# Reworked in-place operand sums, residual accumulation and weight-sum scheduling in the Strassen-style projections of the cross-attention kernel

A Trainium2 kernel in Tile, reviewed for correctness before it was run.

## The reference

~~~python
import numpy as np
import jax
import jax.numpy as jnp
def _softmax(x, axis=-1):
    return jax.nn.softmax(x, axis=axis)
def _gelu(x):
    return jax.nn.gelu(x, approximate=True)
def _silu(x):
    return jax.nn.silu(x)
def _sigmoid(x):
    return jax.nn.sigmoid(x)
def _layernorm(x, axis=-1, eps=1e-05):
    m = jnp.mean(x, axis=axis, keepdims=True)
    v = jnp.var(x, axis=axis, keepdims=True)
    return (x - m) / jnp.sqrt(v + eps)
def _scatter_add(tgt, idx, src, axis=0):
    return tgt.at[idx].add(src)
def _segment_sum(src, seg, n):
    return jax.ops.segment_sum(src, seg, n)
kernel_name = 'mk_xattn_seq_d1_seqx_r4_d89dcf'
def setup_inputs(seed: int=0):
    np.random.seed(seed)
    _w = jnp.asarray
    def _rec_inputs():
        import jax
        import jax.numpy as jnp
        _rk = jax.random.key(seed)
        x = -0.000125 + 0.9999 * jax.random.normal(jax.random.fold_in(_rk, 1), (8, 256, 1024), jnp.float32)
        _lenS = 256 - jax.random.randint(jax.random.fold_in(_rk, 7), (8,), 0, max(1, 256 // 4) + 1, jnp.int32)
        _lenS2 = 256 - jax.random.randint(jax.random.fold_in(_rk, 8), (8,), 0, max(1, 256 // 4) + 1, jnp.int32)
        _ctx_4096P = jax.random.normal(jax.random.fold_in(_rk, 11), (8, 16, 1024), jnp.float32)
        _ctx_4096c = jax.random.dirichlet(jax.random.fold_in(_rk, 511), 0.3 * jnp.ones((16,), jnp.float32), (8, 256))
        _ctx_4096t = jnp.einsum('bsk,bkd->bsd', _ctx_4096c, _ctx_4096P)
        _ctx_4096t = _ctx_4096t * jax.lax.rsqrt(jnp.mean(jnp.square(_ctx_4096t)) + 1e-12) * 0.953939
        ctx_4096 = 0.000227908 + 0.99994 * (_ctx_4096t + 0.3 * jax.random.normal(jax.random.fold_in(_rk, 611), (8, 256, 1024), jnp.float32))
        _validS = jnp.arange(256)[None, :] < _lenS[:, None]
        _validS2 = jnp.arange(256)[None, :] < _lenS2[:, None]
        _causal = jnp.tril(jnp.ones((256, 256), dtype=bool))
        mask_BxS2_bf1 = jnp.ones((8, 256), dtype=bool)
        return (x, ctx_4096, mask_BxS2_bf1)
    x, ctx_4096, mask_BxS2_bf1 = _rec_inputs()
    def _L0_xattn_setup():
        import jax, jax.numpy as jnp
        import numpy as np
        HIDDEN = 1024
        HEADS = 32
        HEAD_DIM = HIDDEN // HEADS
        LN_EPS = 1e-05
        def _split_heads(x):
            B, S, _ = x.shape
            return x.reshape(B, S, HEADS, HEAD_DIM).transpose(0, 2, 1, 3)
        key = jax.random.key(seed)
        ks = jax.random.split(key, 7)
        B, S, SLOTS = (2, 1024, 128)
        hidden_states = jax.random.normal(ks[0], (B, S, HIDDEN), dtype=jnp.float32)
        memory_keys = jax.random.normal(ks[1], (B, SLOTS, HIDDEN), dtype=jnp.float32)
        memory_values = jax.random.normal(ks[2], (B, SLOTS, HIDDEN), dtype=jnp.float32)
        attention_mask = jnp.ones((B, SLOTS), dtype=jnp.bool_)
        Wq = jax.random.normal(ks[3], (HIDDEN, HIDDEN), dtype=jnp.float32) / np.sqrt(HIDDEN)
        Wout = jax.random.normal(ks[4], (HIDDEN, HIDDEN), dtype=jnp.float32) / np.sqrt(HIDDEN)
        ln_gamma = jnp.ones((HIDDEN,), dtype=jnp.float32)
        ln_beta = jnp.zeros((HIDDEN,), dtype=jnp.float32)
        return dict(hidden_states=hidden_states, memory_keys=memory_keys, memory_values=memory_values, attention_mask=attention_mask, Wq=Wq, Wout=Wout, ln_gamma=ln_gamma, ln_beta=ln_beta)
    _L0_xattn_all = _L0_xattn_setup()
    _L0_xattn_in = {k: v for k, v in _L0_xattn_all.items() if k in ('Wq', 'Wout', 'ln_gamma', 'ln_beta')}
    del _L0_xattn_all
    return {'x': x, 'ctx_4096': ctx_4096, 'mask_BxS2_bf1': mask_BxS2_bf1, 'L0_xattn_Wq': _L0_xattn_in['Wq'], 'L0_xattn_Wout': _L0_xattn_in['Wout'], 'L0_xattn_ln_gamma': _L0_xattn_in['ln_gamma'], 'L0_xattn_ln_beta': _L0_xattn_in['ln_beta']}
def reference(x, ctx_4096, mask_BxS2_bf1, L0_xattn_Wq, L0_xattn_Wout, L0_xattn_ln_gamma, L0_xattn_ln_beta):
    import jax
    import jax.numpy as jnp
    def _L0_xattn_ref(hidden_states, memory_keys, memory_values, attention_mask, Wq, Wout, ln_gamma, ln_beta):
        import jax, jax.numpy as jnp
        import numpy as np
        HIDDEN = 1024
        HEADS = 32
        HEAD_DIM = HIDDEN // HEADS
        LN_EPS = 1e-05
        def _split_heads(x):
            B, S, _ = x.shape
            return x.reshape(B, S, HEADS, HEAD_DIM).transpose(0, 2, 1, 3)
        residual = hidden_states
        mu = jnp.mean(hidden_states, axis=-1, keepdims=True)
        var = jnp.var(hidden_states, axis=-1, keepdims=True)
        x = (hidden_states - mu) * jax.lax.rsqrt(var + LN_EPS) * ln_gamma + ln_beta
        Q = _split_heads(x @ Wq.T)
        K = _split_heads(memory_keys)
        V = _split_heads(memory_values)
        scale = HEAD_DIM ** (-0.5)
        scores = jnp.einsum('bhsd,bhtd->bhst', Q, K) * scale
        mask = attention_mask[:, None, None, :]
        scores = jnp.where(mask, scores, -jnp.inf)
        probs = jax.nn.softmax(scores, axis=-1)
        attn = jnp.einsum('bhst,bhtd->bhsd', probs, V)
        B, _, S, _ = attn.shape
        attn = attn.transpose(0, 2, 1, 3).reshape(B, S, HIDDEN)
        out = attn @ Wout.T
        return residual + out
    x = _L0_xattn_ref(x, ctx_4096, ctx_4096, mask_BxS2_bf1, L0_xattn_Wq, L0_xattn_Wout, L0_xattn_ln_gamma, L0_xattn_ln_beta)
    return x
_drawn_inputs = setup_inputs
def setup_inputs(seed=0):
    import zlib
    import numpy as np
    out = dict(_drawn_inputs(seed))
    spreads = {'L0_xattn_ln_gamma': (1.0, 0.2), 'L0_xattn_ln_beta': (0.0, 0.362)}
    factors = {}
    for name, (base, spread) in spreads.items():
        noise = np.random.default_rng([zlib.crc32(name.encode()), seed]).standard_normal(out[name].shape)
        drawn = base * np.exp(spread * noise) if base else spread * noise
        out[name] = jnp.asarray(drawn.astype(out[name].dtype))
    for name, factor in factors.items():
        out[name] = (out[name] * factor).astype(out[name].dtype)
    return out
~~~

## The kernel before

This version passed the check below.

~~~python
import math
from contextlib import ExitStack
from functools import partial
import concourse.bass as bass
import concourse.tile as tile
from concourse import mybir
from concourse.bass import ds, ts
from concourse.masks import make_identity
from concourse._compat import with_exitstack
F32 = mybir.dt.float32
U8 = mybir.dt.uint8
AF = mybir.ActivationFunctionType
ALU = mybir.AluOpType
P = 128
HEADS = 32
LN_EPS = 1e-5
MASKED = 3.0e38
NO_SCORE = 1.0e38
@with_exitstack
def xattn_kernel(
    ctx: ExitStack,
    tc: tile.TileContext,
    x: bass.AP,
    kv: bass.AP,
    mask: bass.AP,
    wq_: bass.AP,
    woT: bass.AP,
    gamma: bass.AP,
    beta: bass.AP,
    out: bass.AP,
):
    nc = tc.nc
    B, S, D = x.shape
    T = mask.shape[2]
    HD = D // HEADS
    NC = D // P
    NQ = NC
    NH = P // HD
    NS = S // P
    NT = T // P
    NO = D // 512
    K = 32
    NA = P // K
    NI = T // (2 * K)
    assert NH == 4 and NS == 2 and NT == 2 and S == 256 and T == 256 and NA == 4
    NEG_SCALE = -1.0 / math.sqrt(HD)
    N = B * NQ
    const = ctx.enter_context(tc.tile_pool(name="const", bufs=1))
    xp = ctx.enter_context(tc.tile_pool(name="xp", bufs=2))
    rp = ctx.enter_context(tc.tile_pool(name="rp", bufs=3))
    lnp = ctx.enter_context(tc.tile_pool(name="lnp", bufs=2))
    kp = ctx.enter_context(tc.tile_pool(name="kp", bufs=2))
    vp = ctx.enter_context(tc.tile_pool(name="vp", bufs=2))
    atp = ctx.enter_context(tc.tile_pool(name="atp", bufs=3))
    ep = ctx.enter_context(tc.tile_pool(name="ep", bufs=4))
    ptp = ctx.enter_context(tc.tile_pool(name="ptp", bufs=3))
    asp = ctx.enter_context(tc.tile_pool(name="asp", bufs=2))
    up = ctx.enter_context(tc.tile_pool(name="up", bufs=1))
    sm = ctx.enter_context(tc.tile_pool(name="sm", bufs=8))
    dram = ctx.enter_context(tc.tile_pool(name="dram", bufs=1, space=bass.MemoryType.DRAM))
    PS = bass.MemoryType.PSUM
    ps_s = ctx.enter_context(tc.tile_pool(name="ps_s", bufs=4, space=PS))
    ps_v = ctx.enter_context(tc.tile_pool(name="ps_v", bufs=2, space=PS))
    ps_q = ctx.enter_context(tc.tile_pool(name="ps_q", bufs=1, space=PS))
    ps_o = ctx.enter_context(tc.tile_pool(name="ps_o", bufs=1, space=PS))
    ident = const.tile([P, P], F32, tag="ident", name="ident")
    make_identity(nc, ident)
    mhalf = const.tile([P, NS], F32, tag="mhalf", name="mhalf")
    nc.gpsimd.memset(mhalf, -0.5)
    ctx.enter_context(tc.manual_schedule())
    busy = ps_s.tile([P, P], F32, tag="sc", name="busy")
    for _ in range(32):
        nc.tensor.transpose(busy, ident, ident)
    xs, ks, vs, rs = {}, {}, {}, {}
    def load_x(b, s, h=None):
        if b not in xs:
            xs[b] = xp.tile([P, NS, D], F32, tag="x", name=f"x_{b}")
        cols = ds(0, D) if h is None else ts(h, 512)
        nc.sync.dma_start(xs[b][:, s, cols], x[b, ts(s, P), cols])
    def load_k(n):
        b, g = divmod(n, NQ)
        ks[n] = kp.tile([P, 2, T], F32, tag="k", name=f"k_{n}")
        nc.sync.dma_start(
            ks[n], kv[b, g // 2, :, : 2 * T].rearrange("p (g t) -> p g t", g=2)
        )
    def load_v(n):
        b, g = divmod(n, NQ)
        vs[n] = vp.tile([P, NI, 2 * P], F32, tag="v", name=f"v_{n}")
        nc.sync.dma_start(
            vs[n], kv[b, g // 2, :, 2 * T :].rearrange("p (i v) -> p i v", i=NI)
        )
    def load_res(b, s, h):
        rs[b, s, h] = rp.tile([P, 512], F32, tag="r", name=f"r_{b}_{s}_{h}")
        nc.sync.dma_start(rs[b, s, h], x[b, ts(s, P), ts(h, 512)])
    gam = const.tile([P, NC], F32, tag="gam", name="gam")
    bet = const.tile([P, NC], F32, tag="bet", name="bet")
    gs = const.tile([P, NC], F32, tag="gs", name="gs")
    qa = const.tile([P, NQ, S + 1], F32, tag="qa", name="qa")
    wq = const.tile([P, NC, NC, P], F32, tag="wq", name="wq")
    NK = NC // 2
    ring = const.tile([P, NK, NK, P], F32, tag="ring", name="ring")
    sums_x = const.tile([P, 2, NK, NA, K], F32, tag="sx", name="sx")
    kept = {
        name: dram.tile([P, NK, NK * P], F32, tag=name, name=f"kept_{name}")
        for name in ("T1", "B11", "T3")
    }
    wo = const.tile([P, 7, NK, 512], F32, tag="wo", name="wo")
    B11, B21, B22, T1, T2, T3, T4 = range(7)
    B12 = T1
    def load_wq(o):
        nc.sync.dma_start(wq[:, o], wq_[o])
    def load_wo(which, pair):
        k, h = {B11: (0, 0), B21: (1, 0), B12: (0, 1), B22: (1, 1)}[which]
        rows = woT[ds((NK * k + 2 * pair) * P, 2 * P), ts(h, 512)]
        nc.sync.dma_start(
            wo[:, which, ts(pair, 2)], rows.rearrange("(c p) q -> p c q", c=2)
        )
    def sum_wo(which, c):
        a, b, op = {
            T3: (B22, B12, ALU.subtract), T2: (T3, B11, ALU.add),
            T4: (B21, T2, ALU.subtract), T1: (B12, B11, ALU.subtract),
        }[which]
        nc.gpsimd.tensor_tensor(wo[:, which, c], wo[:, a, c], wo[:, b, c], op)
    mks = {}
    def load_mask(b):
        mks[b] = sm.tile([P, T], U8, tag="mk", name=f"mk_{b}", bufs=2)
        nc.sync.dma_start(mks[b], mask[:, b].to_broadcast([P, T]))
    nc.scalar.dma_start(gam, gamma)
    nc.scalar.dma_start(bet, beta)
    for s in range(NS):
        for h in range(2):
            load_x(0, s, h)
    load_wq(0)
    load_k(0)
    load_mask(0)
    load_x(1, 0)
    load_wq(1)
    load_x(1, 1)
    for o in range(2, 5):
        load_wq(o)
    load_k(2)
    load_v(0)
    for o in range(5, 8):
        load_wq(o)
    xnTs, mvs, rstds = {}, {}, {}
    sts = {}
    def ln_stats(b, s, parts=range(3)):
        if s == 0 and 0 in parts:
            mvs[b] = sm.tile([P, NS, 2], F32, tag="mv", name=f"mv_{b}", bufs=2)
            rstds[b] = sm.tile([P, NS], F32, tag="rstd", name=f"rstd_{b}", bufs=2)
        if 0 in parts:
            sts[b, s] = sm.tile([P, 2, 6], F32, tag="st", name=f"st_{b}_{s}", bufs=2)
        for h in range(2):
            if h in parts:
                nc.vector.bn_stats(sts[b, s][:, h, :], xs[b][:, s, ts(h, 512)])
        if 2 not in parts:
            return
        nc.vector.bn_aggr(mvs[b][:, s, :], sts[b, s].rearrange("p h k -> p (h k)"))
        ve = sm.tile([P, 1], F32, tag="ve", name=f"ve_{b}_{s}", bufs=2)
        nc.vector.tensor_scalar(ve, mvs[b][:, s, 1:2], LN_EPS, None, ALU.add)
        nc.gpsimd.tensor_tensor(rstds[b][:, s : s + 1], ve, mhalf[:, :1], ALU.pow)
    def ln_norm(b, s, engine):
        if engine is nc.scalar:
            shift = sm.tile([P, 1], F32, tag="shift", name=f"shift_{b}_{s}", bufs=2)
            nc.gpsimd.tensor_scalar(
                shift, mvs[b][:, s, 0:1], rstds[b][:, s : s + 1], -1.0, ALU.mult, ALU.mult
            )
            engine.activation(
                xs[b][:, s, :], xs[b][:, s, :], AF.Identity,
                bias=shift, scale=rstds[b][:, s : s + 1],
            )
            return
        engine.tensor_scalar(
            xs[b][:, s, :], xs[b][:, s, :], mvs[b][:, s, 0:1], rstds[b][:, s : s + 1],
            ALU.subtract, ALU.mult,
        )
    xnT0 = lnp.tile([P, NC, S + 1], F32, tag="xnT", name="xnT_0")
    xnTs[0] = lambda c: xnT0[:, c, :]
    px0 = {}
    def transpose_x0(s):
        for g in range(2):
            px0[s, g] = ps_v.tile([P, NC // 2, P], F32, tag="pv", name=f"px0_{s}_{g}")
            for i in range(NC // 2):
                nc.tensor.transpose(
                    px0[s, g][:, i, :], xs[0][:, s, ts(NC // 2 * g + i, P)], ident
                )
    def copy_x0(s, c, engine):
        to, pt = xnT0[:, c, ts(s, P)], px0[s, c // (NC // 2)][:, c % (NC // 2), :]
        g, b = gam[:, c : c + 1], bet[:, c : c + 1]
        if engine is nc.scalar:
            nc.scalar.activation(to, pt, AF.Identity, bias=b, scale=g)
        else:
            nc.vector.tensor_scalar(to, pt, g, b, ALU.mult, ALU.add)
    def first_q(s, chunks=range(NC)):
        if s == 0:
            pqs[0] = ps_q.tile([P, 512], F32, tag="pq", name="pq_0")
        cols = ds(0, P) if s == 0 else ds(P, P + 1)
        for c in chunks:
            nc.tensor.matmul(
                pqs[0][:, cols], wq[:, 0, c, :], xnT0[:, c, cols],
                start=(c == chunks[0]), stop=(c == chunks[-1]),
            )
        nc.scalar.activation(qa[:, 0, cols], pqs[0][:, cols], AF.Copy, scale=NEG_SCALE)
    xes, px1 = {}, {}
    def transpose_x1(p):
        if p == 0:
            tile_ = lnp.tile([P, NC * (S + 1)], F32, tag="xnT", name="xnT_1")
            px1["to"] = tile_[:, : NC * S].rearrange("p (c t) -> p c t", c=NC)
            xnTs[1] = lambda c: px1["to"][:, c, :]
        pt = px1[p] = ps_v.tile([P, 2, S], F32, tag="pv", name=f"px1_{p}")
        for i in range(2):
            for s in range(NS):
                nc.tensor.transpose(pt[:, i, ts(s, P)], xs[1][:, s, ts(2 * p + i, P)], ident)
    def copy_x1(p):
        nc.scalar.copy(px1["to"][:, ts(p, 2), :], px1.pop(p))
    def blocks_x(b, s):
        if s == 0:
            xes[b] = xp.tile([P, NA, NC, NS, K], F32, tag="x", name=f"xe_{b}")
        nc.vector.transpose(
            xes[b][:, :, :, s, :],
            xs[b][:, s, :].rearrange("p (c q k) -> p q c k", c=NC, q=NA),
        )
    def move_x(b, part):
        if 0 in part:
            tile_ = lnp.tile([P, NC * (S + 1)], F32, tag="xnT", name=f"xnT_{b}")
            xnT = tile_[:, : NC * S].rearrange(
                "p (a c s k) -> p a c s k", a=NA, c=NC, s=NS
            )
            to_move[b] = xnT
            xnTs[b] = lambda c: xnT[:, :, c, :, :]
        for i in part:
            a, q = i % NA, (i + i // NA) % NA
            nc.sync.dma_start(to_move[b][ts(q, K), a], xes[b][ts(a, K), q])
    to_move, pqs = {}, {}
    def make_q(n, second=False, chunks=range(NC)):
        b, o = divmod(n, NQ)
        if chunks[0] == 0:
            if second:
                bank = ps_o.tile([P, 512], F32, tag="po", name=f"pq_{n}")
            else:
                bank = ps_q.tile([P, 512], F32, tag="pq", name=f"pq_{n}")
            pqs[n] = bank[:, : S + 1] if b == 0 else bank[:, :S]
        for c in chunks:
            nc.tensor.matmul(
                pqs[n], wq[:, o, c, :], xnTs[b](c), start=(c == 0), stop=(c == NC - 1),
            )
    def copy_q(n):
        b, o = divmod(n, NQ)
        if b == 0:
            nc.scalar.activation(qa[:, o], pqs.pop(n), AF.Copy, scale=NEG_SCALE)
        elif b == 1:
            nc.scalar.activation(
                qa[:, o, :S], pqs.pop(n), AF.Identity, bias=qa[:, o, S : S + 1],
            )
        else:
            nc.scalar.activation(
                qa[:, o, :S].rearrange("p (s a k) -> p a s k", s=NS, a=NA),
                pqs.pop(n).rearrange("p (a s k) -> p a s k", s=NS, a=NA),
                AF.Identity, bias=qa[:, o, S : S + 1],
            )
    def fold(o):
        nc.gpsimd.tensor_tensor(
            wq[:, o], wq[:, o], gs.unsqueeze(2).to_broadcast([P, NC, P]), ALU.mult
        )
    SPLIT = 3
    SOON, LATE = 0, NK
    W_AT = {"B12": (SOON, 0), "B22": (SOON, NK), "B11": (LATE, 0), "B21": (LATE, NK),
            "T2": (SOON, 0), "T3": (SOON, 0), "T4": (LATE, 0)}
    def weights(name, o):
        if name == "ring":
            return ring[:, o]
        first, k = W_AT[name]
        return wq[:, first + o, ds(k, NK)]
    def sum_wq(to, o):
        to, a, b, op = {
            "T1": ("ring", "B12", "B11", ALU.subtract), "T3": ("T3", "B22", "B12", ALU.subtract),
            "T2": ("T2", "T3", "B11", ALU.add), "T4": ("T4", "B21", "T2", ALU.subtract),
        }[to]
        nc.gpsimd.tensor_tensor(weights(to, o), weights(a, o), weights(b, o), op)
    def keep_wq(name, half):
        pair = ts(half, 2)
        if name == "T1":
            nc.sync.dma_start(kept[name][:, pair], ring[:, pair].rearrange("p o c q -> p o (c q)"))
        else:
            first, k = W_AT[name]
            nc.sync.dma_start(
                kept[name][:, pair].rearrange("p o (c q) -> p o c q", c=NK),
                wq[:, ds(first + 2 * half, 2), ds(k, NK)],
            )
    def load_ring(name, half):
        pair = ts(half, 2)
        nc.sync.dma_start(ring[:, pair].rearrange("p o c q -> p o (c q)"), kept[name][:, pair])
    Q_PRODUCTS = (
        ("S1", "ring", True), ("S4", "B22", False), ("A11", "ring", True), ("S2", "T2", False),
        ("S3", "ring", False), ("A22", "T4", False), ("A12", "B21", True),
    )
    def x_part(b, name):
        if name in ("S1", "S3"):
            return sums_x[:, 0]
        if name == "S2":
            return sums_x[:, 1]
        s, k = {"A11": (0, 0), "A12": (0, 1), "A21": (1, 0), "A22": (1, 1), "S4": (1, 0),
                "P1": (0, 0)}[name]
        return to_move[b][:, :, ts(k, NK), s, :].rearrange("p a c k -> p c a k")
    def sum_x(b, name):
        one, two, op = {
            "S1": ("A21", "A22", ALU.add), "S2": ("S1", "A11", ALU.subtract),
            "S4": ("A12", "S2", ALU.subtract), "S3": ("A22", "S2", ALU.subtract),
        }[name]
        nc.gpsimd.tensor_tensor(x_part(b, name), x_part(b, one), x_part(b, two), op)
    def query_product(b, p):
        name, which, begins = Q_PRODUCTS[p]
        if begins:
            pqs[b] = ps_q.tile([P, NK, P], F32, tag="pq", name=f"pq_{b}_{name}")
        x_ = x_part(b, name)
        for o in range(NK):
            w = weights(which, o)
            for c in range(NK):
                nc.tensor.matmul(
                    pqs[b][:, o, :], w[:, c], x_[:, c], start=begins and o + c == 0,
                    stop=c == NK - 1, skip_group_check=True,
                )
    def copy_product(b, p):
        first, s = ((SOON, 1), (SOON, 0), (LATE, 0), (SOON, 0), (SOON, 1), (LATE, 1), (LATE, 0))[p]
        to = qa[:, first : first + NK, ts(s, P)]
        if p in (0, 1, 2, 5):
            for o in range(NK):
                nc.scalar.activation(
                    x_part(b, "P1")[:, o] if p == 2 else to[:, o],
                    pqs[b][:, o, :].rearrange("p (a k) -> p a k", a=NA) if p == 2 else pqs[b][:, o, :],
                    AF.Identity, bias=qa[:, first + o, S : S + 1],
                )
        elif p == 6:
            nc.vector.tensor_tensor(
                to.rearrange("p o (a k) -> p o a k", a=NA),
                pqs[b].rearrange("p o (a k) -> p o a k", a=NA), x_part(b, "P1"), ALU.add,
            )
        else:
            nc.vector.tensor_tensor(to, pqs[b], to, ALU.add)
    mbs, scs, pTs, pvs, ats, pos = {}, {}, {}, {}, {}, {}
    def mask_bias(b):
        mbs[b] = sm.tile([P, T], F32, tag="mb", name=f"mb_{b}", bufs=2)
        nc.vector.tensor_scalar(mbs[b], mks.pop(b), 1.0, -MASKED, ALU.subtract, ALU.mult)
    def scores(n, part=range(NS)):
        if 0 in part:
            scs[n] = [
                ps_s.tile([P, NS, T], F32, tag="sc", name=f"sc_{n}_{j}") for j in range(NH)
            ]
        for s in part:
            for j in range(NH):
                r = slice(j * HD, (j + 1) * HD)
                nc.tensor.matmul(
                    scs[n][j][:, s, :], qa[r, n % NQ, ts(s, P)], ks[n - n % 2][r, n % 2, :],
                    start=True, stop=True,
                )
    def softmax(*args):
        for _ in softmax_parts(*args):
            pass
    tails = []
    def softmax_parts(n, copies=(), between=(), hooks={}, fill=()):
        fill = list(fill)
        def fill_in():
            if fill:
                fill.pop(0)()
        pss = scs[n]
        pT = pTs[n] = ptp.tile([P, 2, NI, NH, NS, K], F32, tag="pT", name=f"pT_{n}")
        pc = asp.tile([P, NI, NH, NS, K], F32, tag="pc", name=f"pc_{n}")
        es, mns, dens = {}, {}, {}
        def exps(j, part=range(NS)):
            if 0 in part:
                es[j] = ep.tile([P, NS, T], F32, tag="e", name=f"e_{n}_{j}")
                mns[j] = sm.tile([P, NS], F32, tag="mn", name=f"mn_{n}_{j}")
                dens[j] = sm.tile([P, NS], F32, tag="den", name=f"den_{n}_{j}")
            e, mn, den = es[j], mns[j], dens[j]
            for s in part:
                nc.vector.tensor_tensor_reduce(
                    out=e[:, s, :], in0=pss[j][:, s, :], in1=mbs[n // NQ], scale=1.0,
                    scalar=NO_SCORE, op0=ALU.add, op1=ALU.min, accum_out=mn[:, s : s + 1],
                )
                nc.scalar.activation(
                    e[:, s, :], e[:, s, :], AF.Exp, bias=mn[:, s : s + 1], scale=-1.0,
                    accum_out=den[:, s : s + 1],
                )
        def normalize(j):
            rden = sm.tile([P, NS], F32, tag="rden", name=f"rden_{n}_{j}")
            nc.vector.reciprocal(rden, dens[j])
            for s in range(NS):
                nc.gpsimd.tensor_scalar(
                    es[j][:, s, :], es[j][:, s, :], rden[:, s : s + 1], 1.0,
                    ALU.mult, ALU.mult,
                )
        def blocks(j):
            nc.vector.transpose(
                pT[:, :, :, j, :, :].rearrange("p a i s k -> p (a i) s k"),
                es[j].rearrange("p s (b t) -> p b s t", t=K),
            )
        def aside(j):
            nc.scalar.copy(pc[:, :, ts(j, 2)], pT[:, 1, :, ts(j, 2)])
        if n == 0:
            for j in range(NH - 1):
                exps(j, (0,))
            yield
            exps(NH - 1, (0,))
            fill_in()
            yield
            for j in range(NH):
                exps(j, (1,))
            normalize(0)
            fill_in()
        else:
            exps(0)
            while tails:
                tails.pop()()
            for done in list(pvs):
                copy_at(done)
            exps(1)
            exps(2)
            normalize(0)
            exps(3)
        if n <= NQ:
            for copy in copies:
                copy()
        for hook in hooks.get(0, ()):
            hook()
        normalize(1)
        fill_in()
        blocks(0)
        for hook in hooks.get(1, ()):
            hook()
        normalize(2)
        fill_in()
        blocks(1)
        aside(0)
        normalize(3)
        fill_in()
        blocks(2)
        while fill:
            fill_in()
        if n > NQ:
            for copy in copies:
                copy()
        def tail():
            blocks(3)
            aside(1)
            for r in range(2):
                nc.sync.dma_start(pT[ts(2 * r, K), 1], pT[ts(2 * r + 1, K), 0])
            for load in between:
                load()
            for r in range(2):
                nc.sync.dma_start(pT[ts(2 * r + 1, K), 0], pc[ts(2 * r, K)])
        if n < NQ:
            tails.append(tail)
        else:
            tail()
        yield
    def values(n):
        pvs[n] = [
            ps_v.tile([P, 2, NS, K], F32, tag="pv", name=f"pv_{n}_{r}") for r in range(2)
        ]
        pT = pTs.pop(n)
        for i in range(NI):
            for j in range(NH):
                for r in range(2):
                    nc.tensor.matmul(
                        pvs[n][r][j * HD : (j + 1) * HD],
                        vs[n - n % 2][ts(r, 2 * K), i, ds(n % 2 * P + j * HD, HD)],
                        pT[ts(r, 2 * K), :, i, j, :, :],
                        start=(i == 0), stop=(i == NI - 1),
                    )
    def copy_at(n):
        b, c = divmod(n, NQ)
        k, c = divmod(c, NK)
        if c == 0:
            ats[b, k] = atp.tile([P, NK, NS, NA, K], F32, tag="at", name=f"at_{b}_{k}")
        for r, pv in enumerate(pvs.pop(n)):
            nc.scalar.copy(
                ats[b, k][:, c, :, ts(r, 2), :], pv.rearrange("p a s k -> p s a k")
            )
    PRODUCTS = (
        ("A11", B11, True), ("A12", B21, False), ("S2", T2, True), ("S3", T3, False),
        ("A22", T4, False), ("S1", T1, True), ("S4", B22, False),
    )
    STEPS = ((0, 0, 0), (4, 0, 3), (0, 1, 2), (0, 2, 2), (0, 2, 1), (0, 1, 2), (0, 0, 3), (0, 1, 2),
             (0, 2, 0))
    ENDS = ((0, 0, 4),) * 7 + ((0, 0, 0),)
    assert all(sum(map(sum, one)) == len(PRODUCTS) * NK for one in (STEPS, ENDS))
    def operand(b, name):
        if name == "S1":
            return s1s[b]
        s, k = {"A11": (0, 0), "A12": (0, 1), "A21": (1, 0), "A22": (1, 1),
                "S3": (1, 0), "S2": (0, 0), "S4": (0, 1)}[name]
        return ats[b, k][:, :, s].rearrange("p c a k -> p c (a k)")
    def sum_at(b, name):
        if name == "S1":
            s1s[b] = up.tile([P, NK, P], F32, tag="s1", name=f"s1_{b}")
        one, two, op = {
            "S1": ("A21", "A22", ALU.add), "S3": ("A11", "A21", ALU.subtract),
            "S2": ("S1", "A11", ALU.subtract), "S4": ("A12", "S2", ALU.subtract),
        }[name]
        nc.gpsimd.tensor_tensor(operand(b, name), operand(b, one), operand(b, two), op)
    s1s, us = {}, {}
    def product_steps(b, steps):
        for step in steps:
            p, c = divmod(step, NK)
            name, which, begins = PRODUCTS[p]
            if begins and c == 0:
                pos[b] = ps_o.tile([P, 512], F32, tag="po", name=f"po_{b}_{name}")
            nc.tensor.matmul(
                pos[b], operand(b, name)[:, c], wo[:, which, c],
                start=begins and c == 0, stop=c == NK - 1,
                skip_group_check=not begins,
            )
    def keep(b, name, plus=None):
        us[name] = up.tile([P, 512], F32, tag=name, name=f"{name}_{b}")
        if plus is None:
            nc.scalar.copy(us[name], pos[b])
        else:
            nc.vector.tensor_tensor(us[name], pos[b], us[plus], ALU.add)
    def add_res(b, s, h, name):
        r = rs[b, s, h]
        nc.gpsimd.tensor_tensor(r, r, us[name], ALU.add)
    def store(b, s, h, po=None):
        r = rs.pop((b, s, h))
        nc.vector.tensor_tensor(r, pos[b] if po is None else po, r, ALU.add)
        nc.sync.dma_start(out[b, ts(s, P), ts(h, 512)], r)
    def project(po, b, s, h, chunks):
        for c in chunks:
            k, i = divmod(c, NK)
            w = {(0, 0): wo[:, B11], (1, 0): wo[:, B21], (1, 1): wo[:, B22], (0, 1): b12}[k, h]
            nc.tensor.matmul(
                po, ats[b, k][:, i, s].rearrange("p a k -> p (a k)"), w[:, i],
                start=(c == 0), stop=(c == NC - 1),
            )
    b12 = wq[:, :2].rearrange("p o c q -> p (o c q)").rearrange("p (c q) -> p c q", c=NK)
    def load_b12(c):
        nc.sync.dma_start(b12[:, c], woT[ts(c, P), ts(1, 512)])
    START = 3
    BATCH0 = (1, 2, 1, 1, 2, 1, 2, 1, 2, 0)
    new_qs, made = [], START
    for n in range(N):
        k = min(BATCH0[n] if n < len(BATCH0) else 1, NQ * SPLIT - made)
        new_qs.append(range(made, made + k))
        made += k
    firsts = {NQ * (b - 1) + 2: b for b in range(SPLIT, B)}
    products = {n + p: (b, p) for n, b in firsts.items() for p in range(len(Q_PRODUCTS))}
    assert not any(n in products and new_qs[n] for n in range(N))
    loads, stats, norms, trans, moves, biases, masks = (
        {n: [] for n in range(N)} for _ in range(7)
    )
    for b in range(1, B):
        first = NQ * (b - 1) + 2
        if b == 1:
            when = dict(moves=())
        elif b == 2:
            when = dict(
                loads=(0, 1), stats=(2, 3), norms=(3, 3), trans=(4, 4),
                moves=tuple(4 + i // 4 for i in range(16)),
            )
        else:
            when = dict(
                loads=(first - 12, first - 11), stats=(first - 10, first - 9),
                norms=(first - 8, first - 7), trans=(first - 7, first - 6),
                moves=tuple(first - 5 + i // 6 for i in range(16)),
            )
        for table, key in (
            (loads, "loads"), (stats, "stats"), (norms, "norms"), (trans, "trans"),
        ):
            for i, n in enumerate(when.get(key, ())):
                assert n < first
                table[n].append((b, i))
        for n in range(N):
            part = [i for i, slot in enumerate(when["moves"]) if slot == n]
            if part:
                assert n < first - 1
                moves[n].append((b, part))
        biases[NQ * b - 3].append(b)
        masks[NQ * b - 5].append(b)
    sums = {n: [] for n in range(N)}
    for n, which, *chunks in (
        (3, T3, 0), (4, T3, 1), (5, T2, 0), (6, T2, 1), (7, T3, 2), (8, T3, 3), (8, T2, 2),
        (10, T2, 3), (10, T4, 0), (11, T4, 1, 2), (12, T4, 3), (12, T1, 0), (13, T1, 1, 2), (14, T1, 3),
    ):
        sums[n] += [partial(sum_wo, which, c) for c in chunks]
    for n, which, *chunks in (
        (9, "T1", 0, 1), (12, "T1", 2), (13, "T1", 3), (14, "T3", 0, 1), (15, "T3", 2, 3),
        (16, "T2", 0, 1), (18, "T2", 2, 3), (19, "T4", 0, 1), (20, "T4", 2, 3),
    ):
        sums[n] += [partial(sum_wq, which, o) for o in chunks]
    for n, b in firsts.items():
        for slot, name in ((n - 2, "S1"), (n - 2, "S2"), (n, "S4"), (n + 1, "S3")):
            sums[slot].append(partial(sum_x, b, name))
    streams = {n: [] for n in range(N)}
    for n, name, half in (
        (9, "B11", 0), (10, "B11", 1), (12, "T1", 0), (14, "T1", 1), (15, "T3", 0), (16, "T3", 1),
    ):
        streams[n].append(partial(keep_wq, name, half))
    for n, b in firsts.items():
        for slot, name in ((n - 2, "T1"), (n, "B11"), (n + 2, "T3")):
            if b > SPLIT or name != "T1":
                streams[slot] += [partial(load_ring, name, half) for half in range(2)]
    ln_stats(0, 0)
    ln_stats(0, 1, (0,))
    ln_norm(0, 0, nc.vector)
    ln_stats(0, 1, (1, 2))
    transpose_x0(0)
    early, late = (0, 1, 2, 3, 6, 7), (4, 5)
    for c in early + late:
        copy_x0(0, c, nc.vector if c > 5 else nc.scalar)
    nc.gpsimd.tensor_copy(xnT0[:, :, S], bet)
    ln_norm(0, 1, nc.vector)
    first_q(0, early + late)
    mask_bias(0)
    transpose_x0(1)
    scores(0, (0,))
    for c in range(NC):
        copy_x0(1, c, nc.scalar if c < NC // 2 else nc.vector)
    first = softmax_parts(0, (partial(copy_q, 1),), (), {}, [
        partial(ln_stats, 1, 0), partial(ln_stats, 1, 1),
        partial(ln_norm, 1, 0, nc.vector), partial(ln_norm, 1, 1, nc.scalar),
    ])
    next(first)
    first_q(1)
    make_q(1, second=True, chunks=range(2))
    next(first)
    scores(0, (1,))
    make_q(1, second=True, chunks=range(2, NC))
    make_q(2)
    for _ in first:
        pass
    copy_q(2)
    steps, evacuations = {}, {n: [] for n in range(N + 1)}
    for b in range(B - 1):
        done, ends = 0, b == B - 2
        for i, counts in enumerate(ENDS if ends else STEPS):
            n = NQ * (b + 1) + i
            for place, k in enumerate(counts):
                steps.setdefault((n, place), []).append((b, range(done, done + k)))
                done += k
        for i, *what in (
            (1, keep, "p1"), (2, store, 0, 0), (3, keep, "u2", "p1"),
            (4, keep, "u3", "p1"), (5 if ends else 6, store, 1, 0), (6 if ends else 7, store, 1, 1),
            (7 if ends else 8, store, 0, 1),
        ):
            evacuations[NQ * (b + 1) + i].append((what[0], b, *what[1:]))
    def project_steps(n, place):
        for one in steps.get((n, place), ()):
            product_steps(*one)
    last = None
    for n in range(N):
        b, i = divmod(n - NQ, NQ)
        new_q = new_qs[n]
        between = []
        if n % 2 and n + 1 < N:
            between.append(partial(load_v, n + 1))
        elif n % 2 == 0 and n + 4 < N:
            between.append(partial(load_k, n + 4))
        if b >= 0 and i in (0, 1, 3, 4):
            s, h = {0: (0, 0), 1: (1, 0), 3: (1, 1), 4: (0, 1)}[i]
            between.append(partial(load_res, b, s, h))
        between += [partial(load_x, *args) for args in loads[n]]
        between += [partial(load_mask, one) for one in masks[n]]
        if n < NQ:
            which, pair = (
                (B12, 0), (B22, 0), (B11, 0), (B12, 1), (B22, 1), (B11, 1), (B21, 0), (B21, 1)
            )[n]
            between.append(partial(load_wo, which, pair))
        if N - NQ <= n < N - NQ + NK:
            between.append(partial(load_b12, n - (N - NQ)))
        if n + 1 < N:
            scores(n + 1)
        project_steps(n, 0)
        hooks, now, behind = {}, [], []
        for what, one, *args in evacuations[n]:
            if what is keep and args == ["p1"] and one < B - 2:
                keep(one, "p1")
            elif one == B - 2:
                now.append(partial(what, one, *args))
            else:
                hooks.setdefault(0 if i in (2, 3, 4, 6) else 1, []).append(partial(what, one, *args))
        if n >= 2:
            values(n - 2)
        project_steps(n, 1)
        copies = [partial(copy_q, q) for q in new_q[:1]]
        for q in new_q[:1]:
            make_q(q)
        if n in products:
            query_product(*products[n])
            copies.append(partial(copy_product, *products[n]))
        for one in now:
            one()
        fill = []
        if n < 2:
            transpose_x1(2 * n)
            transpose_x1(2 * n + 1)
            fill = [partial(copy_x1, 2 * n), partial(copy_x1, 2 * n + 1)]
        elif n < NQ:
            fill = [partial(ln_stats, *args, parts=(i,)) for args in stats[n] for i in range(3)]
            fill += [partial(blocks_x, *args) for args in trans[n]]
        if n + 1 < N:
            softmax(n + 1, copies, between, hooks, fill)
        else:
            copy_at(n - 2)
            for load in between:
                load()
        if n >= NQ:
            for args in stats[n]:
                ln_stats(*args)
        for args in norms[n]:
            ln_norm(*args, nc.scalar)
        if n >= NQ:
            for args in trans[n]:
                blocks_x(*args)
        for args in moves[n]:
            move_x(*args)
        for stream in streams[n]:
            stream()
        for one in biases[n]:
            mask_bias(one)
        project_steps(n, 2)
        for one in sums[n]:
            one()
        if b >= 0:
            for name in {1: ("S1", "S3", "S2"), 2: ("S4",)}.get(i, ()):
                sum_at(b, name)
            if i in (2, 4, 5):
                add_res(b, *{2: (1, 0, "p1"), 4: (1, 1, "u3"), 5: (0, 1, "u2")}[i])
        for q in new_q[1:]:
            make_q(q, second=True)
            copy_q(q)
        if n == 0:
            nc.gpsimd.tensor_scalar(gs, gam, NEG_SCALE, 1.0, ALU.mult, ALU.mult)
        if n < NQ:
            fold(n)
        if not new_qs[n] and n - 2 > N - NQ:
            chunks = [c for c in range(NQ) if N - NQ + c <= n - 3]
            if last is None:
                last = ps_q.tile([P, 512], F32, tag="pq", name="po_last")
                made = 0
            project(last, B - 1, 0, 0, chunks[made:])
            made = len(chunks)
    ends = [(B - 1, s, h) for h in range(NO) for s in range(NS)]
    pos = {end: ps_s.tile([P, 512], F32, tag="sc", name=f"po_{end[1]}_{end[2]}") for end in ends[1:]}
    pos[ends[0]] = last
    values(N - 2)
    copy_at(N - 2)
    again = xp.tile([P, NS, D], F32, tag="x", name="x_again")
    for s in range(NS):
        nc.sync.dma_start(again[:, s, :], x[B - 1, ts(s, P), :])
    for b, s, h in ends:
        rs[b, s, h] = again[:, s, ts(h, 512)]
    project(last, *ends[0], range(made, NQ - 2))
    project(pos[ends[1]], *ends[1], range(NQ - 2))
    values(N - 1)
    copy_at(N - 1)
    project(pos[ends[2]], *ends[2], range(NQ - 1))
    for i, end in enumerate(ends):
        project(pos[end], *end, range((NQ - 2, NQ - 2, NQ - 1, 0)[i], NQ))
        store(*end, pos[end])
def kernel(x, ctx_4096, mask_BxS2_bf1, L0_xattn_Wq, L0_xattn_Wout, L0_xattn_ln_gamma, L0_xattn_ln_beta):
    import numpy as np
    import concourse.bacc as bacc
    from concourse.bass_utils import run_bass_kernel_spmd
    x = np.ascontiguousarray(x)
    v = np.ascontiguousarray(ctx_4096)
    B, T, D = v.shape
    order = np.arange(T).reshape(T // 64, 2, 32).transpose(1, 0, 2).reshape(T)
    keys = v.transpose(0, 2, 1)[:, :, order].reshape(B, D // 256, 2, P, T)
    keys = keys.transpose(0, 1, 3, 2, 4).reshape(B, D // 256, P, 2 * T)
    values = v.reshape(B, T // 64, 64, D // 256, 256).transpose(0, 3, 2, 1, 4)
    values = np.tile(values.reshape(B, D // 256, 64, 4 * T), (1, 1, 2, 1))
    arrays = {
        "x": x,
        "kv": np.concatenate([keys, values], axis=3),
        "mask": np.ascontiguousarray(np.asarray(mask_BxS2_bf1)[:, order]).view(np.uint8)[None],
        "wq": np.ascontiguousarray(
            np.asarray(L0_xattn_Wq).reshape(D // P, P, D // P, P).transpose(0, 3, 2, 1)
        ),
        "woT": np.ascontiguousarray(np.asarray(L0_xattn_Wout).T),
        "gamma": np.ascontiguousarray(np.asarray(L0_xattn_ln_gamma).reshape(-1, P).T),
        "beta": np.ascontiguousarray(np.asarray(L0_xattn_ln_beta).reshape(-1, P).T),
    }
    arrays = {f"in_{n}_dram": a for n, a in arrays.items()}
    nc = bacc.Bacc(
        "TRN2", target_bir_lowering=False, num_devices=1, dynamic_dma_scratch_size=1024
    )
    args = [
        nc.dram_tensor(n, a.shape, mybir.dt.from_np(a.dtype), kind="ExternalInput").ap()
        for n, a in arrays.items()
    ]
    args.append(nc.dram_tensor("out_0_dram", x.shape, F32, kind="ExternalOutput").ap())
    with tile.TileContext(nc) as tc:
        xattn_kernel(tc, *args)
    r = run_bass_kernel_spmd(nc, [arrays], core_ids=[0])
    return r.results[0]["out_0_dram"]
~~~

## The change

The output projection's seven-product scheme is rearranged so that S3, S2, S1 and S4 are formed in that order. Only S2 has its own tile, and S1 takes the place of A11. The intermediates u2 and u3 disappear, because P1 and the partial PSUM sums are now added straight into the residual tiles. That frees 4 KiB per partition, which goes to a third `pc` buffer. The weight sums are divided between GpSimd and VectorE, the ring reloads move into `between` of the same trip, and the x sums S2 and S4 move to other slots, to even out the engines and the DMA queue.

~~~diff
--- before.py
+++ after.py
@@ -53,9 +53,9 @@
     vp = ctx.enter_context(tc.tile_pool(name="vp", bufs=2))
     atp = ctx.enter_context(tc.tile_pool(name="atp", bufs=3))
     ep = ctx.enter_context(tc.tile_pool(name="ep", bufs=4))
     ptp = ctx.enter_context(tc.tile_pool(name="ptp", bufs=3))
-    asp = ctx.enter_context(tc.tile_pool(name="asp", bufs=2))
+    asp = ctx.enter_context(tc.tile_pool(name="asp", bufs=3))
     up = ctx.enter_context(tc.tile_pool(name="up", bufs=1))
     sm = ctx.enter_context(tc.tile_pool(name="sm", bufs=8))
     dram = ctx.enter_context(tc.tile_pool(name="dram", bufs=1, space=bass.MemoryType.DRAM))
     PS = bass.MemoryType.PSUM
@@ -270,14 +270,14 @@
         if name == "ring":
             return ring[:, o]
         first, k = W_AT[name]
         return wq[:, first + o, ds(k, NK)]
-    def sum_wq(to, o):
+    def sum_wq(to, o, engine):
         to, a, b, op = {
             "T1": ("ring", "B12", "B11", ALU.subtract), "T3": ("T3", "B22", "B12", ALU.subtract),
             "T2": ("T2", "T3", "B11", ALU.add), "T4": ("T4", "B21", "T2", ALU.subtract),
         }[to]
-        nc.gpsimd.tensor_tensor(weights(to, o), weights(a, o), weights(b, o), op)
+        engine.tensor_tensor(weights(to, o), weights(a, o), weights(b, o), op)
     def keep_wq(name, half):
         pair = ts(half, 2)
         if name == "T1":
             nc.sync.dma_start(kept[name][:, pair], ring[:, pair].rearrange("p o c q -> p o (c q)"))
@@ -484,22 +484,22 @@
              (0, 2, 0))
     ENDS = ((0, 0, 4),) * 7 + ((0, 0, 0),)
     assert all(sum(map(sum, one)) == len(PRODUCTS) * NK for one in (STEPS, ENDS))
     def operand(b, name):
-        if name == "S1":
-            return s1s[b]
+        if name == "S2":
+            return s2s[b]
         s, k = {"A11": (0, 0), "A12": (0, 1), "A21": (1, 0), "A22": (1, 1),
-                "S3": (1, 0), "S2": (0, 0), "S4": (0, 1)}[name]
+                "S3": (1, 0), "S1": (0, 0), "S4": (0, 1)}[name]
         return ats[b, k][:, :, s].rearrange("p c a k -> p c (a k)")
     def sum_at(b, name):
-        if name == "S1":
-            s1s[b] = up.tile([P, NK, P], F32, tag="s1", name=f"s1_{b}")
+        if name == "S2":
+            s2s[b] = up.tile([P, NK, P], F32, tag="s2", name=f"s2_{b}")
         one, two, op = {
-            "S1": ("A21", "A22", ALU.add), "S3": ("A11", "A21", ALU.subtract),
-            "S2": ("S1", "A11", ALU.subtract), "S4": ("A12", "S2", ALU.subtract),
+            "S3": ("A11", "A21", ALU.subtract), "S2": ("A22", "S3", ALU.subtract),
+            "S1": ("S2", "A11", ALU.add), "S4": ("A12", "S2", ALU.subtract),
         }[name]
         nc.gpsimd.tensor_tensor(operand(b, name), operand(b, one), operand(b, two), op)
-    s1s, us = {}, {}
+    s2s, p1s = {}, {}
     def product_steps(b, steps):
         for step in steps:
             p, c = divmod(step, NK)
             name, which, begins = PRODUCTS[p]
@@ -509,17 +509,17 @@
                 pos[b], operand(b, name)[:, c], wo[:, which, c],
                 start=begins and c == 0, stop=c == NK - 1,
                 skip_group_check=not begins,
             )
-    def keep(b, name, plus=None):
-        us[name] = up.tile([P, 512], F32, tag=name, name=f"{name}_{b}")
-        if plus is None:
-            nc.scalar.copy(us[name], pos[b])
-        else:
-            nc.vector.tensor_tensor(us[name], pos[b], us[plus], ALU.add)
-    def add_res(b, s, h, name):
+    def keep_p1(b):
+        p1s[b] = up.tile([P, 512], F32, tag="p1", name=f"p1_{b}")
+        nc.scalar.copy(p1s[b], pos[b])
+    def add_p1(b, s, h):
         r = rs[b, s, h]
-        nc.gpsimd.tensor_tensor(r, r, us[name], ALU.add)
+        nc.gpsimd.tensor_tensor(r, r, p1s[b], ALU.add)
+    def take(b, s, h):
+        r = rs[b, s, h]
+        nc.vector.tensor_tensor(r, pos[b], r, ALU.add)
     def store(b, s, h, po=None):
         r = rs.pop((b, s, h))
         nc.vector.tensor_tensor(r, pos[b] if po is None else po, r, ALU.add)
         nc.sync.dma_start(out[b, ts(s, P), ts(h, 512)], r)
@@ -577,28 +577,29 @@
         masks[NQ * b - 5].append(b)
     sums = {n: [] for n in range(N)}
     for n, which, *chunks in (
         (3, T3, 0), (4, T3, 1), (5, T2, 0), (6, T2, 1), (7, T3, 2), (8, T3, 3), (8, T2, 2),
-        (10, T2, 3), (10, T4, 0), (11, T4, 1, 2), (12, T4, 3), (12, T1, 0), (13, T1, 1, 2), (14, T1, 3),
+        (9, T2, 3), (11, T4, 0, 1), (12, T4, 2, 3), (12, T1, 0), (13, T1, 1, 2), (14, T1, 3),
     ):
         sums[n] += [partial(sum_wo, which, c) for c in chunks]
-    for n, which, *chunks in (
-        (9, "T1", 0, 1), (12, "T1", 2), (13, "T1", 3), (14, "T3", 0, 1), (15, "T3", 2, 3),
-        (16, "T2", 0, 1), (18, "T2", 2, 3), (19, "T4", 0, 1), (20, "T4", 2, 3),
+    for n, which, o, engine in (
+        (9, "T1", 0, nc.gpsimd), (12, "T1", 1, nc.vector), (13, "T1", 2, nc.vector),
+        (14, "T1", 3, nc.gpsimd), (14, "T3", 0, nc.gpsimd), (14, "T3", 1, nc.vector),
+        (15, "T3", 2, nc.gpsimd), (15, "T3", 3, nc.vector), (16, "T2", 0, nc.gpsimd),
+        (17, "T2", 1, nc.vector), (19, "T2", 2, nc.gpsimd), (19, "T2", 3, nc.vector),
+        (20, "T4", 0, nc.gpsimd), (20, "T4", 1, nc.vector), (21, "T4", 2, nc.gpsimd),
+        (21, "T4", 3, nc.vector),
     ):
-        sums[n] += [partial(sum_wq, which, o) for o in chunks]
-    for n, b in firsts.items():
-        for slot, name in ((n - 2, "S1"), (n - 2, "S2"), (n, "S4"), (n + 1, "S3")):
-            sums[slot].append(partial(sum_x, b, name))
-    streams = {n: [] for n in range(N)}
+        sums[n].append(partial(sum_wq, which, o, engine))
+    away, rings = {n: [] for n in range(N)}, {n: [] for n in range(N)}
     for n, name, half in (
-        (9, "B11", 0), (10, "B11", 1), (12, "T1", 0), (14, "T1", 1), (15, "T3", 0), (16, "T3", 1),
+        (9, "B11", 0), (10, "B11", 1), (13, "T1", 0), (15, "T1", 1), (15, "T3", 0), (16, "T3", 1),
     ):
-        streams[n].append(partial(keep_wq, name, half))
+        away[n].append(partial(keep_wq, name, half))
     for n, b in firsts.items():
         for slot, name in ((n - 2, "T1"), (n, "B11"), (n + 2, "T3")):
             if b > SPLIT or name != "T1":
-                streams[slot] += [partial(load_ring, name, half) for half in range(2)]
+                rings[slot] += [partial(load_ring, name, half) for half in range(2)]
     ln_stats(0, 0)
     ln_stats(0, 1, (0,))
     ln_norm(0, 0, nc.vector)
     ln_stats(0, 1, (1, 2))
@@ -636,10 +637,9 @@
             for place, k in enumerate(counts):
                 steps.setdefault((n, place), []).append((b, range(done, done + k)))
                 done += k
         for i, *what in (
-            (1, keep, "p1"), (2, store, 0, 0), (3, keep, "u2", "p1"),
-            (4, keep, "u3", "p1"), (5 if ends else 6, store, 1, 0), (6 if ends else 7, store, 1, 1),
+            (1, keep_p1), (2, store, 0, 0), (3, take, 0, 1), (4, take, 1, 1), (5 if ends else 6, store, 1, 0), (6 if ends else 7, store, 1, 1),
             (7 if ends else 8, store, 0, 1),
         ):
             evacuations[NQ * (b + 1) + i].append((what[0], b, *what[1:]))
     def project_steps(n, place):
@@ -653,11 +653,12 @@
         if n % 2 and n + 1 < N:
             between.append(partial(load_v, n + 1))
         elif n % 2 == 0 and n + 4 < N:
             between.append(partial(load_k, n + 4))
-        if b >= 0 and i in (0, 1, 3, 4):
-            s, h = {0: (0, 0), 1: (1, 0), 3: (1, 1), 4: (0, 1)}[i]
-            between.append(partial(load_res, b, s, h))
+        between += rings[n]
+        if b >= 0:
+            for s, h in {1: ((0, 0), (0, 1)), 2: ((1, 1),), 3: ((1, 0),)}.get(i, ()):
+                between.append(partial(load_res, b, s, h))
         between += [partial(load_x, *args) for args in loads[n]]
         between += [partial(load_mask, one) for one in masks[n]]
         if n < NQ:
             which, pair = (
@@ -670,10 +671,10 @@
             scores(n + 1)
         project_steps(n, 0)
         hooks, now, behind = {}, [], []
         for what, one, *args in evacuations[n]:
-            if what is keep and args == ["p1"] and one < B - 2:
-                keep(one, "p1")
+            if what is keep_p1 and one < B - 2:
+                keep_p1(one)
             elif one == B - 2:
                 now.append(partial(what, one, *args))
             else:
                 hooks.setdefault(0 if i in (2, 3, 4, 6) else 1, []).append(partial(what, one, *args))
@@ -701,8 +702,10 @@
         else:
             copy_at(n - 2)
             for load in between:
                 load()
+        if b >= 0 and i == 1:
+            sum_at(b, "S2")
         if n >= NQ:
             for args in stats[n]:
                 ln_stats(*args)
         for args in norms[n]:
@@ -711,20 +714,23 @@
             for args in trans[n]:
                 blocks_x(*args)
         for args in moves[n]:
             move_x(*args)
-        for stream in streams[n]:
-            stream()
+        for one in away[n]:
+            one()
         for one in biases[n]:
             mask_bias(one)
         project_steps(n, 2)
+        if b >= 0:
+            for name in {0: ("S3",), 2: ("S1", "S4")}.get(i, ()):
+                sum_at(b, name)
+        for slot, name in ((n + 2, "S1"), (n + 1, "S2"), (n + 1, "S4"), (n - 1, "S3")):
+            if slot in firsts:
+                sum_x(firsts[slot], name)
+        if b >= 0 and i in (2, 3, 4):
+            add_p1(b, *{2: (0, 1), 3: (1, 1), 4: (1, 0)}[i])
         for one in sums[n]:
             one()
-        if b >= 0:
-            for name in {1: ("S1", "S3", "S2"), 2: ("S4",)}.get(i, ()):
-                sum_at(b, name)
-            if i in (2, 4, 5):
-                add_res(b, *{2: (1, 0, "p1"), 4: (1, 1, "u3"), 5: (0, 1, "u2")}[i])
         for q in new_q[1:]:
             make_q(q, second=True)
             copy_q(q)
         if n == 0:
~~~

## The check

The check is the build for the chip, then a run in the instruction-level simulator with its race detector on. The run must end, and the outputs must be finite and agree with the reference within bounds. The ways it can end:

A. it passes
B. a data race: two accesses to the same memory (SBUF, PSUM or DRAM) that nothing orders, a PSUM bank conflict among them
C. a semaphore race: a wait that different increments can meet, or an increment or clear that is not ordered with a wait and can change what the wait sees
D. deadlock or hang: instructions wait on each other for ever, whether the build finds the cycle, the simulator stops, or the run times out
E. NaN or inf turns up in an output or on the way
F. wrong values: finite, but they differ from the reference by more than the check allows
G. a read of memory that was never written or still holds another tile's data, or an access out of bounds
H. the build refuses the kernel: no space, an operand or instruction that the hardware rules do not allow, or a check of the builder such as low-precision accumulation
I. the chip stops the program with an error

## The review, before the run

The algebra comes first. S3 = A11−A21, S2 = A22−S3 = A21+A22−A11, S1 = S2+A11 = A21+A22 and S4 = A12−S2 all hold. Each in-place overwrite follows the last raw read:
- A21 is overwritten at i=0 and is never a product operand.
- A11 is multiplied at i=1 place 0 and overwritten by S1 at i=2.
- A12's last chunk is read at i=2 place 1, before S4.

Residuals are safe. C12 = P1+S2T2+S1T1+S4B22 and C22 = P1+S2T2+S3T3+S1T1 still come out. Each `take` falls after its product group and before the next matmul into `pos`. It has one PSUM input, within the limit given in the Trainium skill's "PSUM — Partial Sum Buffer". Pool `rp` peaks at three live tiles: (0,0) is stored at i=2 before (1,0) loads at i=3.

Weight sums are safe. T1[o] precedes T3[o], and the T3 halves are kept at 15 and 16 before T2 starts at 16 and 19. B11 is kept at 9 and 10 before T4 at 20. Query use of each `wq[:, o]` ends (o=0 at 10, o=7 at 17) before its overwrite. T2 is ready at 19 for use at 21, and T4 at 21 for use at 23.

Ring reloads now sit in `between`, still after `query_product` of the same trip. The x sums at first−2, first−1 and first+1 keep their order. `move_x` ends at first−3.

SBUF is unchanged: `up` falls from 8 to 4 KiB per partition, and `asp` gains one 4 KiB buffer.

The place that deserves the least trust is the lifetime of `ats[b, 0]` in `atp`, which still has `bufs=3`. Previously its (0,0) quarter held S2 and its (1,0) quarter held S3. Their last reads were steps 11 and 15, so the tile was free after i=4 place 1. S1 lived in its own `up` tile.

Now `"S1": (0, 0)` puts S1 inside `ats[b, 0]`. S1 is product 5, steps 20 to 23. By `STEPS`, the cumulative counts after i=0..5 are 0, 7, 10, 14, 17 and 20. Steps 20–22 therefore run at i=6 place 2 and step 23 at i=7 place 1.

Count tiles of tag `at` for b=0:
- `ats[0,0]` is first written at n=2 and now read until n=15 place 1.
- `ats[0,1]` is first written at n=6 and read by S4 until n=16 place 1.
- `ats[1,0]` is first written at n=10 and needed well beyond that.
- `ats[1,1]` is first written by `copy_at(12)` inside `softmax(15)`, at n=14.

That makes four live tiles for three slots. The write at n=14 comes before both the place 2 reads of that trip and the place 1 read of n=15.

Engine slack does not rescue it. Under `manual_schedule`, ScalarE stands at the first `nc.scalar.copy` of `copy_at(12)`, waiting for `ats[0,0]` to be released. TensorE can run S1 chunks 0–2 and `scores(16)`. It then reaches `values(13)` at n=15, which comes before `project_steps(n, 1)`.

`values(13)` needs two `pv` tiles. `ps_v` has `bufs=2`, and both are held by `pvs[12]` until `copy_at(12)` reads them. The cycle is closed: the copy waits for S1 chunk 3, chunk 3 stands behind `values(13)`, and `values(13)` waits for the copy. The slot allocator should find this at build. The extra buffer went to `asp`, which does not help.

No undefined names remain: `keep`, `us`, `s1s` and `streams` are all replaced. Numerics only reassociate fp32 sums.

Chances: A 4%, B 1%, C 1%, D 89%, E 0%, F 1%, G 2%, H 2%, I 0%.
Forecast: D.

## The result

The version deadlocked.

~~~text
DeadlockException: Deadlock detected!
Tile at_1_1_2213 (needed by I-2214, InstTensorCopy from kernel.py::476) is waiting for a slot of tag 'at' of pool 'atp' (bufs=3); all of that tag's slots are held by at_0_0_636, at_0_1_1160, at_1_0_1691.
Tile pv_13_0_2296 (needed by I-2298, InstMatmult from kernel.py::464) is waiting for a slot of tag 'pv' of pool 'ps_v' (bufs=2); all of that tag's slots are held by pv_12_0_2161, pv_12_1_2162.
If the tiles on a line above must be live at the same time, raise bufs= for their tag or give some of them another tag.
  line 797, in kernel: with tile.TileContext(nc) as tc:
~~~

## The repair

A later version passed the same check. Against the failing version:

~~~diff
--- before.py
+++ after.py
@@ -485,10 +485,10 @@
     ENDS = ((0, 0, 4),) * 7 + ((0, 0, 0),)
     assert all(sum(map(sum, one)) == len(PRODUCTS) * NK for one in (STEPS, ENDS))
     def operand(b, name):
-        if name == "S2":
+        if name in ("S2", "S1"):
             return s2s[b]
         s, k = {"A11": (0, 0), "A12": (0, 1), "A21": (1, 0), "A22": (1, 1),
-                "S3": (1, 0), "S1": (0, 0), "S4": (0, 1)}[name]
+                "S3": (1, 0), "S4": (0, 1)}[name]
         return ats[b, k][:, :, s].rearrange("p c a k -> p c (a k)")
     def sum_at(b, name):
         if name == "S2":
@@ -721,7 +721,7 @@
             mask_bias(one)
         project_steps(n, 2)
         if b >= 0:
-            for name in {0: ("S3",), 2: ("S1", "S4")}.get(i, ()):
+            for name in {0: ("S3",), 2: ("S4",), 4: ("S1",)}.get(i, ()):
                 sum_at(b, name)
         for slot, name in ((n + 2, "S1"), (n + 1, "S2"), (n + 1, "S4"), (n - 1, "S3")):
             if slot in firsts:
~~~

## Which parts matter

Each of these was run through the same check:

- only the part of the repair at lines 488 to 491 (from `if name == "S2":`) of the failing version: gave wrong values ("output 0 (8, 256, 1024): relative error 3.242e-01 (under 2e-2 is asked for); farthest at (0, 157, 67): -2.5840156078338623 for -0.19331926107406616")
- only the part of the repair at lines 724 to 724 (from `for name in {0: ("S3",), 2: ("S1", "S4")}.get(i, ()):`) of the failing version: deadlocked, as before

## Why

The fault is the new home of S1. In `operand`, `"S1": (0, 0)` puts S1 into the A11 half of `ats[b, 0]`. Before the change S1 had its own tile of tag `s1`. S1 is product 5, steps 20 to 23, so the new place makes `ats[b, 0]` live far longer.

For b=0, `STEPS` gives cumulative counts 0, 7, 10, 14, 17, 20, 23, 26, 28 over trips n=8 to 16. Before the change the last reads of `ats[0, 0]` were S2 step 11 (n=11, place 1) and S3 step 15 (n=12, place 1). After it, the last reads are S1 steps 20–22 (n=14, place 2) and step 23 (n=15, place 1).

`copy_at(n - 2)` runs inside `softmax(n + 1)` of trip n, so tiles of tag `at` are first written at n=2, 6, 10 and 14. The fourth is `ats[1, 1]`, made by `copy_at(12)`. Pool `atp` has `bufs=3`. At n=14 the slots hold `at_0_0`, `at_0_1` and `at_1_0`, as the message lists.

In code order:
1. `values(12)`, n=14, fills both slots of `ps_v`.
2. The first `nc.scalar.copy` of `copy_at(12)`, n=14, needs a slot for `at_1_1`.
3. S1 steps 20–22, n=14 place 2, read `at_0_0`.
4. `values(13)`, n=15, needs a slot for `pv_13_0`.
5. Step 23, n=15 place 1, is the last reader of `at_0_0`.

Item 2 waits for item 5. Item 5 stands behind item 4 on TensorE. Item 4 waits for `pv_12_0` or `pv_12_1`, whose reader is `copy_at(12)`, item 2. The tool prints the waits of items 2 and 4. The link through step 23 comes from counting and from TensorE keeping code order.

The repair has two parts, and the runs show that both are needed.

- `if name in ("S2", "S1"):` with the loss of `"S1": (0, 0)` moves S1 into the `s2` tile, which removes the late reads of `ats[b, 0]`. Alone it gave wrong values. S1 is then formed at i=2, over S2, while S2 steps 10 and 11 are still to come at i=3. S4 = A12−S2, formed right after, also reads S1 instead of S2. The farthest element, row 157 and column 67, lies in block (1, 0), whose sum contains the S2 product.
- `2: ("S4",), 4: ("S1",)` forms S1 at n=12, after step 11 and after S4, and before step 20. Alone it deadlocked as before, since S1 still sat in `ats[b, 0]`.

Together they are a cure. The last uses of `ats[0, 0]` become step 15 and the A11 read in `sum_at` for S1, both at n=12. The slot is therefore released by work that stands before `copy_at(12)`.

The third `asp` buffer, the engine choice in `sum_wq`, `away` and `rings`, and `take` and `add_p1` stand unchanged in the version that passed. None of them is a link in the cycle above.

The message suggests raising `bufs=`. A fourth `at` slot would cost 4 KiB per partition and would break item 2's wait. Whether it fits is not settled (not run).

## On a chip

No program for the chip came out, because the cycle was found when the kernel was built. Were the same waits emitted, the kernel would hang, since the Trainium skill's "Debugging Trainium Hangs" names an unsatisfiable set of dependencies as a usual cause of hangs; this was not run.

## The review in hindsight

The review was right, and the two waits in its cycle are the two that the tool printed. The deciding step was to treat `"S1": (0, 0)` as a change of lifetime and not only of storage. It took the steps of S1 from `STEPS`, got step 23 at n=15 place 1, and set that against the first write of `ats[1,1]` in `copy_at(12)` at n=14. That made four live tiles for three slots.

It then did not stop at the count. It looked for whether TensorE could reach step 23 while ScalarE waited, and found `values(13)` in the way, with both `pv` slots held by `pvs[12]`. The message names exactly these tiles.

One link was only asserted: "TensorE can run S1 chunks 0–2 and `scores(16)`". That rests on VectorE finishing all four `exps` reductions of `softmax(15)` and then `store` of (1, 0), which frees the `sc` and `po` banks. The code bears this out, because those VectorE instructions stand before `normalize(1)`, the first that needs an `Exp` behind the blocked copy. The message, with a `pv_13_0` matmul as the blocked one, agrees.

## What to carry to other kernels

When a change moves an intermediate into part of an existing tile to save space, recompute the last read of the whole tile, because the slot is held until its last accessor. Count the first writes of that tag against `bufs` at that point in code order. If a write needs a slot whose last reader comes later, follow the reader's engine up to that read and look for a wait on the blocked engine. When the repair moves the value into another tile instead, check that tile's remaining reads too: here the move without the later sum gave wrong values.
